# A change to a kernel

A Trainium2 kernel in raw Bass. Each change is traced through the code before it is run; then its result is given, and at the end why.

## The inputs

From the reference program:

~~~python
kernel_name = 'mk_gnn_resnorm_d4_gnn_r32_8f9b25'
~~~

The reference program's inputs, by name, type and shape:

~~~text
x: float32 [50000, 128]
src: int32 [25000]
dst: int32 [25000]
edge_attr_16: float32 [25000, 16]
L0_gnn_W_neigh: float32 [256, 128]
L0_gnn_b_neigh: float32 [128]
L1_gnn_W1: float32 [128, 128]
L1_gnn_W2: float32 [128, 128]
L2_gnn_Wl: float32 [512, 128]
L2_gnn_bl: float32 [512]
L2_gnn_Wr: float32 [512, 128]
L2_gnn_br: float32 [512]
L2_gnn_We: float32 [512, 16]
L2_gnn_att: float32 [4, 128]
L2_gnn_conv_bias: float32 [128]
L2_gnn_g1: float32 [128]
L2_gnn_beta1: float32 [128]
L2_gnn_W1: float32 [256, 128]
L2_gnn_b1: float32 [256]
L2_gnn_W2: float32 [128, 256]
L2_gnn_b2: float32 [128]
L2_gnn_g2: float32 [128]
L2_gnn_beta2: float32 [128]
L3_gnn_W1: float32 [128, 128]
L3_gnn_att_src1: float32 [2, 64]
L3_gnn_att_dst1: float32 [2, 64]
L3_gnn_b1: float32 [128]
L3_gnn_Wsk1: float32 [128, 128]
L3_gnn_bsk1: float32 [128]
L3_gnn_W2: float32 [128, 128]
L3_gnn_att_src2: float32 [2, 64]
L3_gnn_att_dst2: float32 [2, 64]
L3_gnn_b2: float32 [128]
L3_gnn_Wsk2: float32 [128, 128]
L3_gnn_bsk2: float32 [128]
~~~

## The kernel

This version passes the check below. Parts that the changes do not touch are left out, as marked.

~~~python
from contextlib import ExitStack
import numpy as np
import concourse.bass as bass
from concourse import mybir
F32, I32, F16, BF16, U16 = mybir.dt.float32, mybir.dt.int32, mybir.dt.float16, mybir.dt.bfloat16, mybir.dt.uint16
ALU, ACT, AX = mybir.AluOpType, mybir.ActivationFunctionType, mybir.AxisListType
P = 128
D = 128
NODES, EDGES = 50000, 25000
GB = 4
BLOCK = P * GB
SLOT = 6
NB = -(-NODES // BLOCK)
NPAD = NB * BLOCK
GC, SLOTS = 7, 4
TURN = GC * SLOTS
J = TURN * -(-EDGES // (P * TURN))
EPAD = P * J
TURNS = J // TURN
ROW = D + 4
HEADS, HD = 4, 4 * D
ATT_IN = 16
WD = 2 + ATT_IN
WS = 2
LOW = 256
HIGH = NPAD // LOW
# ... lines 27 to 29 left out
TILE = 2 * P
TILES = NPAD // TILE
RING, HOTS = 8, 3
BANK_BIT, ROW_BITS, HALF_WORDS = 28, 15, 4
STEPB = 6
WORDS = STEPB + 2
STEPS = -(-(TILES + J - 1) // (HOTS * STEPB)) * HOTS * STEPB
BATCHES = STEPS // STEPB
EQ = EPAD // TILE
EV, FED = 4, 20
SLICE, SLICES_IN = 6, 4
STEP_BLOCKS = [(b, min(P, STEPS - b)) for b in range(0, STEPS, P)]
OUT_STEPS = 85
# ... lines 43 to 48 left out
    def __init__(self, nc, name, freed=""):
        self.nc, self.name, self.stack, self.sems = nc, name, ExitStack(), []
        self.freed_names, self.freed = freed.split(), []
# ... lines 52 to 58 left out
    def sb(self, name, shape, dt=F32):
        return self.stack.enter_context(self.nc.sbuf_tensor(f"{self.name}_{name}", shape, dt))
    def ps(self, name, shape, dt=F32):
        return self.stack.enter_context(self.nc.psum_tensor(f"{self.name}_{name}", shape, dt))
    def sem(self, name):
        s = self.nc.alloc_semaphore(f"{self.name}_{name}")
        self.sems.append(s)
        return s
# ... lines 67 to 74 left out
    base, order = 0, False
def slot_sems(ph, name, slots=SLOT):
    sems = Slots(ph.sem(f"{name}{s}") for s in range(slots))
    if name in ph.freed_names:
        sems.base = 1
        ph.freed.append(sems)
    return sems
def order_sem(ph, name, per_turn=1):
# ... lines 83 to 85 left out
        sems.base = SLOT * per_turn
        ph.freed.append(sems)
    return sems
def done(engine, sems, turn, s, per_turn=1):
    if sems.order:
        engine.wait_ge(sems[s], (turn * SLOT + s + 1) * per_turn + sems.base)
        return
    engine.wait_ge(sems[s], (turn + 1) * per_turn + sems.base)
def free(engine, sems, turn, s, per_turn=1):
# ... lines 95 to 100 left out
def bank_free(engine, sems, turn, s, per_turn=1, banks=1):
# ... lines 102 to 111 left out
def constants(nc, keep, stack):
    def sb(name, shape, dt=F32):
        return stack.enter_context(nc.sbuf_tensor(name, shape, dt))
    keep.ident, keep.ones = sb("ident", [P, P]), sb("ones", [P, P])
    keep.ident_h, keep.ones_h = sb("ident_h", [P, P], F16), sb("ones_h", [P, P], F16)
    keep.tri_h, keep.iota_h = sb("tri_h", [P, P], F16), sb("iota_h", [P, LOW], F16)
    keep.ones_b, keep.ident_b = sb("ones_b", [P, P], BF16), sb("ident_b", [P, P], BF16)
    keep.eps, keep.minus_half, keep.minus_one = (sb(n, [P, GB]) for n in ("eps", "minus_half", "minus_one"))
    keep.node_of, keep.from_one, keep.chunk_no = sb("node_of", [P, TILE]), sb("from_one", [P, STEPS]), sb("chunk_no", [P, 2])
    keep.node_no = sb("node_no", [P, 2])
    with Phase(nc, "const") as ph:
# ... lines 123 to 125 left out
        with nc.Block() as block:
            @block.gpsimd
            def _(pool):
# ... lines 129 to 136 left out
                pool.affine_select(out=keep.ident[:, :], in_=keep.ident[:, :], compare_op=ALU.not_equal, fill=1.0,
                                   base=0, pattern=[[-1, P]], channel_multiplier=1).then_inc(shaped, 1)
                pool.affine_select(out=keep.tri_h[:, :], in_=keep.ones_h[:, :], compare_op=ALU.is_gt, fill=0.0,
                                   base=0, pattern=[[1, P]], channel_multiplier=-1).then_inc(shaped, 1)
            @block.vector
            def _(dve):
# ... lines 143 to 147 left out
                dve.tensor_copy(keep.iota_h[:, :], iota_i[:, :])
                dve.tensor_copy(keep.node_of[:, :], node_i[:, :])
                dve.tensor_copy(keep.from_one[:, :], from_one_i[:, :])
                dve.tensor_copy(keep.chunk_no[:, :], chunk_i[:, :])
                dve.tensor_scalar(keep.node_no[:, :], chunk_i[:, :], -1.0, None, ALU.add)
# ... lines 153 to 159 stand in the diff
        key_i = ph.sb("key_i", [P, J], I32)
        onehot = ph.sb("onehot", [P, SLOTS, GC, digits], F16)
        digs = ph.sb("digs", [P, SLOTS, GC])
        place = ph.sb("place", [P, SLOTS, GC])
        place_i = ph.sb("place_i", [P, SLOTS, GC], I32)
        pay_s = ph.sb("pay_s", [P, SLOTS, GC, words])
        junk = ph.sb("junk", [P, 4, digits])
        hist = ph.sb("hist", [P, digits], F16)
        zero_h = ph.sb("zero_h", [P, P], F16)
        one_row = ph.sb("one_row", [P, digits])
        upto = ph.sb("upto", [P, digits])
        base = ph.sb("base", [P, digits])
        banks = ph.ps("banks", [P, 8, 512])
        hist_ps, total_ps, before_ps = (banks[:, i, :] for i in range(3))
        run_ps = [banks[:, 3 + q, :] for q in range(4)]
        loaded, digit_ready = ph.sem("loaded"), ph.sem("digit_ready")
        chain = ph.sem("chain")
        digs_ready, hot_ready, hot_used = ph.sem("digs_ready"), ph.sem("hot_ready"), ph.sem("hot_used")
        hist_done, hist_read = ph.sem("hist_done"), ph.sem("hist_read")
        sums_done, base_ready = ph.sem("sums_done"), ph.sem("base_ready")
        digs2_ready, hot2_ready = ph.sem("digs2_ready"), ph.sem("hot2_ready")
        run_ready, ranked = ph.sem("run_ready"), ph.sem("ranked")
        placed, go = ph.sem("placed"), ph.sem("go")
# ... lines 183 to 189 stand in the diff
            @block.scalar
            def _(act):
                ph.free_slots(act)
            @block.vector
            def _(dve):
                dve.memset(zero_h[:, :], 0.0)
                dve.memset(one_row[:, :], 1.0)
                dve.sem_inc(hot_used, SLOTS)
                dve.sem_inc(ranked, 4)
                dve.memset(onehot[:, :], 0.0).then_inc(digit_ready, 1)
                dve.wait_ge(loaded, n_loads)
                dve.wait_ge(digit_ready, 1)
                dve.tensor_copy(key_i[:, :], pay[:, :, 0]).then_inc(chain, 1)
                dve.wait_ge(chain, 1)
                op, by = (ALU.logical_shift_right, LOW.bit_length() - 1) if high else (ALU.bitwise_and, LOW - 1)
                dve.tensor_scalar(key_i[:, :], key_i[:, :], by, None, op).then_inc(chain, 1)
# ... lines 206 to 208 left out
                def hot(turn, s, copied, made):
                    dve.tensor_copy(digs[:, s, :], dig[:, bass.ds(turn * TURN + s * GC, GC)]).then_inc(copied, 1)
                    dve.wait_ge(copied, turn * SLOTS + s + 1)
                    for k in range(GC):
                        ins = dve.tensor_scalar(onehot[:, s, k, :], keep.iota_h[:, 0:digits], digs[:, s, k:k + 1],
                                                None, ALU.is_equal)
                    ins.then_inc(made, 1)
# ... lines 216 to 242 left out
            def _(pe):
# ... lines 244 to 262 left out
                with pe.Fori(0, TURNS) as turn:
                    for c in range(TURN):
                        if c % GC == 1:
                            pe.wait_ge(hot2_ready, turn * SLOTS + c // GC + 1)
                        pe.wait_ge(ranked, turn * TURN + c + 1)
# ... lines 268 to 271 left out
                        ins.then_inc(run_ready, 1)
            @block.gpsimd
            def _(pool):
                with pool.Fori(0, TURNS) as turn:
                    for s in range(SLOTS):
                        pool.wait_ge(placed, turn * (2 * SLOTS) + 2 * s + 2)
                        pool.sem_inc(go, 1)
                        for k in range(GC):
                            pool.indirect_dma_start(
                                out=target, out_offset=bass.IndirectOffsetOnAxis(ap=place_i[:, s, k:k + 1], axis=0),
# ... lines 282 to 290 stand in the diff
        ends_in = ph.sem("ends_in")
        n = 16 if attr is not None else 0
        @block.sync
        def _(sp):
            keys = (dst, src) if attr is not None else (src, dst)
            for i, a in enumerate(keys):
                sp.dma_start(ends[:, i, :], a.rearrange("(p j) -> p j", p=P)).then_inc(ends_in, 16)
            if attr is not None:
                sp.dma_start(pay[:, :, 2:2 + ATT_IN], attr.rearrange("(p j) a -> p j a", p=P)).then_inc(loaded, 16)
        @block.gpsimd
        def _(pool):
            pool.wait_ge(ends_in, 32)
            pool.tensor_copy(pay[:, :, 0], ends[:, 0, :]).then_inc(loaded, 1)
            pool.tensor_copy(pay[:, :, 1], ends[:, 1, :]).then_inc(loaded, 1)
# ... lines 305 to 309 left out
        def _(sp):
            sp.dma_start(pay[:, :, :], rows.rearrange("(p j) w -> p j w", p=P)).then_inc(loaded, 16)
# ... lines 312 to 324 left out
    def sb(n, shape, dt=F32):
        return stack.enter_context(nc.sbuf_tensor(f"{name}_{n}", shape, dt))
# ... lines 327 to 332 left out
        e.key_i = sb("key_i", [P, J], I32)
# ... lines 334 to 343 left out
        ph = more.enter_context(Phase(nc, name + "t"))
        pay, key = ph.sb("pay", [P, J, words]), ph.sb("key", [P, J])
        after, before = ph.sb("after", [P, 1]), ph.sb("before", [P, 1])
# ... lines 347 to 351 left out
        loaded, chain, preset = ph.sem("loaded"), ph.sem("chain"), ph.sem("preset")
# ... lines 353 to 355 left out
        def _(act):
            act.dma_start(pay[:, :, :], view).then_inc(loaded, 16)
            act.wait_ge(preset, 2)
            act.dma_start(after[0:P - 1, :], view[1:P, 0, 0:1]).then_inc(loaded, 16)
            act.dma_start(before[1:P, :], view[0:P - 1, J - 1, 0:1]).then_inc(loaded, 16)
# ... lines 361 to 407 left out
        def _(pe):
            pe.wait_ge(diag_ready, 2)
            pe.matmul(spread[:, :, :], keep.ones[:, :], diag[:, :, :], start=True, stop=True).then_inc(spread_done, 1)
# ... lines 411 to 446 left out
    cand, whole, ends = ph.sb("cand", [P, heads, 2, P]), ph.sb("whole", [P, heads]), ph.sb("ends", [P, 2, heads])
# ... lines 448 to 450 left out
    def __init__(self, engine, sem, first):
        self.engine, self.sem, self.first, self.n = engine, sem, first, 0
# ... lines 453 to 456 left out
    def wait(self, place):
        self.engine.wait_ge(self.sem, self.first + place)
def fix_first(pool, e, agg, fixed, fix_in, fix_done, fix_out):
    bound, width = pool.to_reg(NPAD - 1), agg.shape[1]
    pool.indirect_dma_start(out=fixed[:, 0:width], out_offset=None, in_=agg,
                            in_offset=bass.IndirectOffsetOnAxis(ap=e.fix_i[:, 0:1], axis=0),
                            bounds_check=bound, oob_is_err=False).then_inc(fix_in, 16)
    pool.wait_ge(fix_done, 1)
    pool.indirect_dma_start(out=agg, out_offset=bass.IndirectOffsetOnAxis(ap=e.fix_i[:, 0:1], axis=0),
                            in_=fixed[:, 0:width], in_offset=None, bounds_check=bound,
                            oob_is_err=False).then_inc(fix_out, 16)
# ... lines 468 to 472 left out
        weighed, added, summed = ph.sem("weighed"), ph.sem("added"), ph.sem("summed")
# ... lines 474 to 516 left out
            def _(pe):
                pe.wait_ge(summed, groups)
                pe.matmul(carry_ps[:, 0:D], e.carry[:, :], rows[:, J - 1, 0:D], start=True, stop=True).then_inc(carried, 1)
def edge_sum(nc, keep, name, e, agg, prepare):
    out_width = agg.shape[1]
    with Phase(nc, name, freed="written") as ph:
# ... lines 523 to 526 left out
        scattered, written = slot_sems(ph, "scattered", SLOTS), slot_sems(ph, "written", SLOTS)
        step, summed = ph.sem("step"), ph.sem("summed")
# ... lines 529 to 531 left out
            def _(act):
                ph.free_slots(act)
            @block.sync
            def _(sp):
                pass_on(sp, scattered, written)
# ... lines 537 to 576 left out
            def _(pe):
                pe.wait_ge(summed, TURNS * SLOTS)
                pe.matmul(carry_ps[:, 0:D], e.carry[:, :], msg[:, SLOTS - 1, GC - 1, 0:D], start=True, stop=True)\
                    .then_inc(carried, 1)
def walk_tables(nc, keep, name, rows, words, stack, kept=None, krel_rows=None):
# ... lines 582 to 585 left out
    def sb(n, shape, dt=F32):
        return (stack if kept is None else kept).enter_context(nc.sbuf_tensor(f"{name}_{n}", shape, dt))
    e.other_i, e.krel = sb("other_i", [P, J], I32), sb("krel", [P, STEPS])
    e.table, e.close = sb("table", [1, BATCHES, WORDS], I32), sb("close", [1, TILES], I32)
    def lay_out(ph, block, banks, banks_free):
        pay, key_i = ph.sb("pay", [EQ, TILE, words]), ph.sb("key_i", [EQ, TILE], I32)
        high_i, low_i = ph.sb("high_i", [EQ, TILE], I32), ph.sb("low_i", [EQ, TILE], I32)
        high, low = ph.sb("high", [EQ, TILE], BF16), ph.sb("low", [EQ, TILE], BF16)
# ... lines 594 to 601 left out
        loaded, chain, marked, counted = ph.sem("loaded"), ph.sem("chain"), ph.sem("marked"), ph.sem("counted")
# ... lines 603 to 701 left out
    if krel_rows is not None:
        return e, lambda block, more, banks, banks_free: lay_out(more.enter_context(Phase(nc, name + "w")), block, banks, banks_free)
    with Phase(nc, name + "w") as ph:
        banks = ph.ps("banks", [P, 8, 512])
        with nc.Block() as block:
            lay_out(ph, block, banks, lambda pe: None)
# ... lines 708 to 714 stand in the diff
        ev = ph.sb("ev", [P, EV, 2, width])
        bank = ph.ps("bank", [P, RING * 512])
        got = [ph.sem(f"got{n}") for n in range(7)]
        ready, hot_ready, steps_done = ph.sem("ready"), ph.sem("hot_ready"), ph.sem("steps_done")
        begun, taken, cleared = ph.sem("begun"), ph.sem("taken"), ph.sem("cleared")
# ... lines 720 to 725 stand in the diff
                    pool.wait_ge(got[g % 7], 64 * (g // 7 + 1))
                    pool.sem_inc(ready, 1)
                for g in range(J // 4):
                    for c in range(4 * g, 4 * g + 4):
                        pool.indirect_dma_start(out=rows[:, c, 0:fetched], out_offset=None, in_=table,
                                                in_offset=bass.IndirectOffsetOnAxis(ap=e.other_i[:, c:c + 1], axis=0))\
                            .then_inc(got[g % 7], 16)
                    if g >= 2:
# ... lines 734 to 739 stand in the diff
                with dve.Fori(0, BATCHES // HOTS) as turn:
                    for s in range(HOTS):
                        dve.wait_ge(steps_done, turn * (HOTS * STEPB) + (s + 1) * STEPB)
                        for k in range(STEPB):
                            ins = dve.tensor_scalar(hot[:, s, k, :], keep.node_of[:, :],
                                                    e.krel[:, bass.ds(turn * (HOTS * STEPB) + s * STEPB + k, 1)], None, ALU.is_equal)
                        ins.then_inc(hot_ready, 1)
# ... lines 747 to 813 left out
    def __init__(self, width):
        self.width = width
# ... lines 816 to 828 left out
    def __init__(self, own):
        self.own = own
    def memory(self, ph):
        self.fed = ph.sb("fed", [P, FED, 2, ROW])
        self.loaded = [ph.sem(f"loaded{n}") for n in range(FED)]
# ... lines 834 to 857 left out
    def __init__(self, keep, xt, wl, bl_parts, alpha):
        self.keep, self.xt, self.wl, self.bl_parts, self.alpha = keep, xt, wl, bl_parts, alpha
# ... lines 860 to 862 left out
        copied, staged = ph.sem("copied"), ph.sem("alpha_staged")
# ... lines 864 to 923 left out
class Steps:
    def __init__(self, engine, sem, turn, per_turn):
        self.engine, self.sem, self.first, self.per_turn, self.n = engine, sem, turn * per_turn, per_turn, 0
    def __call__(self, ins):
        ins.then_inc(self.sem, 1)
        self.n += 1
    def wait(self):
        self.engine.wait_ge(self.sem, self.first + self.n)
# ... lines 932 to 945 left out
        ins = dve.bn_stats(stats[:, g, :], r[:, g, :])
# ... lines 947 to 951 left out
        ins = dve.bn_aggr(mv[:, g, :], stats[:, g, :])
# ... lines 953 to 969 left out
        ins = act.activation(out[:, g, 0:D], r[:, g, :], ACT.Identity, bias=shift[:, g:g + 1], scale=rstd[:, g:g + 1])
# ... lines 971 to 973 left out
        ins = dve.tensor_scalar(out[:, g, 0:D], r[:, g, :], mv[:, g, 0:1], rstd[:, g:g + 1], ALU.subtract, ALU.mult)
# ... lines 975 to 980 left out
def pipeline(engine, *stages, per_turn=SLOT, total=NB, written_out=False):
# ... lines 982 to 988 left out
    for turn in range(first):
        steps(turn, True)
    if written_out:
        for turn in range(first, total // per_turn):
            steps(turn, False)
    else:
        with engine.Fori(first, total // per_turn) as turn:
# ... lines 996 to 1002 stand in the diff
        ag = ph.sb("ag", [P, SLOT, GB, ROW])
        shift, q, part = ph.sb("shift", [P, SLOT, GB]), ph.sb("q", [P, SLOT, 2, GB]), ph.sb("part", [P, SLOT, GB])
        rq, ninths = ph.sb("rq", [P, SLOT, 2, GB]), ph.sb("ninths", [P, GB])
        counted, mixed, meaned, inverted = (slot_sems(ph, n) for n in ("counted", "mixed", "meaned", "inverted"))
        mean_steps, pool_step = ph.sem("mean_steps"), ph.sem("pool_step")
        o = ph.sb("o", [P, SLOT, GB, ROW])
        xt, at = ph.sb("xt", [P, SLOT, GB, P]), ph.sb("at", [P, SLOT, GB, P])
        stats, mv, rstd = ph.sb("stats", [P, SLOT, GB, 6]), ph.sb("mv", [P, SLOT, GB, 2]), ph.sb("rstd", [P, SLOT, GB])
# ... lines 1011 to 1013 left out
        chain, parts_split, parts_in = ph.sem("chain"), ph.sem("parts_split"), ph.sem("parts_in")
        weights, added = ph.sem("weights"), slot_sems(ph, "added")
        x_in, ag_in = slot_sems(ph, "x_in"), slot_sems(ph, "ag_in")
        stored = slot_sems(ph, "stored")
        turned, moved, y_ready, x1_ready, steps = (
# ... lines 1019 to 1024 stand in the diff
                sp.dma_start(wa[:, :], w[0:D, :]).then_inc(weights, 16)
                sp.dma_start(wb[:, :], w[D:2 * D, :]).then_inc(weights, 16)
                sp.dma_start(b[:, :], bias.unsqueeze(0)).then_inc(weights, 16)
# ... lines 1028 to 1031 left out
                def load(turn, s, used):
                    sp.wait_ge(turned[s], used)
                    sp.dma_start(ag[:, s], block_rows(agg, turn, s)).then_inc(ag_in[s], 16)
                    sp.wait_ge(y_ready[s], used)
                    sp.dma_start(xt[:, s], block_turned(x_turned, turn, s)).then_inc(x_in[s], 16)
                every_block(sp, load)
            @block.gpsimd
            def _(pool):
                pool.wait_ge(cleared, 2)
                def degree(turn, s):
                    st = Steps(pool, pool_step, turn * SLOT + s, 1)
                    done(pool, ag_in, turn, s, 16)
                    free(pool, sums_ready, turn, s)
                    free(pool, meaned, turn, s)
                    free(pool, added, turn, s)
                    pool.tensor_tensor(q[:, s, 0, :], ag[:, s, :, D], keep.ones[:, 0:GB], ALU.add).then_inc(counted[s], 1)
                    done(pool, counted, turn, s)
# ... lines 1049 to 1067 stand in the diff
                pe.wait_ge(parts_in, 16 * 3 * GB)
                def turn_over(turn, s):
# ... lines 1070 to 1074 left out
                def product(turn, s):
# ... lines 1076 to 1079 left out
                    for g in range(GB):
                        pe.matmul(y_ps[s % YBANKS][:, g, :], xt[:, s, g, :], wa[:, :], start=False, stop=False, skip_group_check=True)
                        ins = pe.matmul(y_ps[s % YBANKS][:, g, :], at[:, s, g, :], wb[:, :], start=False, stop=g == GB - 1,
                                        skip_group_check=True)
# ... lines 1084 to 1086 left out
            def _(act):
                ph.free_slots(act)
                act.wait_ge(cleared, 2)
                def apply(turn, s):
                    done(act, rstd_ready, turn, s)
                    free(act, stored, turn, s, 16)
                    done(act, meaned, turn, s)
# ... lines 1094 to 1099 stand in the diff
                    act.dma_start(block_rows(y1, turn, s), o[:, s]).then_inc(stored[s], 16)
                def move(turn, s):
# ... lines 1102 to 1108 stand in the diff
            def _(dve):
                dve.memset(ninths[:, :], 2.0 / 9.0).then_inc(cleared, 1)
                dve.memset(o[:, :, :, :], 0.0).then_inc(cleared, 1)
                dve.wait_ge(cleared, 2)
                link = linked(dve, chain)
# ... lines 1114 to 1116 left out
                dve.sem_inc(parts_split, 1)
                dve.sem_inc(w_ready, 1)
                def sums(turn, s):
# ... lines 1120 to 1124 left out
                    st.wait()
                    dve.sem_inc(steps, 1)
# ... lines 1127 to 1129 left out
                    st.wait()
                    dve.scalar_tensor_tensor(mv[:, s, :, 1], mv[:, s, :, 1], LN_EPS, q[:, s, 0, :], ALU.add, ALU.mult).then_inc(sums_ready[s], 1)
                def mean(turn, s):
# ... lines 1133 to 1135 left out
                    st.wait()
                    done(dve, counted, turn, s)
                    free(dve, inverted, turn, s)
                    st(dve.reciprocal(rq[:, s], q[:, s]))
# ... lines 1140 to 1146 stand in the diff
        near = ph.sb("near", [P, D])
        ys, ag = ph.sb("ys", [P, SLOT, GB, ROW]), ph.sb("ag", [P, SLOT, GB, D])
        xp, xt = ph.sb("xp", [P, SLOT, GB, D]), ph.sb("xt", [P, SLOT, GB, P])
        o = ph.sb("o", [P, SLOT, GB, D])
        stats, mv, rstd = ph.sb("stats", [P, SLOT, GB, 6]), ph.sb("mv", [P, SLOT, GB, 2]), ph.sb("rstd", [P, SLOT, GB])
        shift = ph.sb("shift", [P, SLOT, GB])
        t_ps = [ph.ps(f"t_ps{q}", [P, GB, P]) for q in range(BANKS)]
        y_ps = [ph.ps(f"y_ps{q}", [P, GB, D]) for q in range(YBANKS)]
        weights, chain, w_ready, w_turned, w_made = (ph.sem(n) for n in ("weights", "chain", "w_ready", "w_turned", "w_made"))
        y_in, ag_in, stored = slot_sems(ph, "y_in"), slot_sems(ph, "ag_in"), slot_sems(ph, "stored")
        xp_ready, turned, moved, y_ready, out_ready = (
            slot_sems(ph, n) for n in ("xp_ready", "turned", "moved", "y_ready", "out_ready"))
        sums_ready, rstd_ready, pool_step, steps = slot_sems(ph, "sums_ready"), slot_sems(ph, "rstd_ready"), ph.sem("pool_step"), ph.sem("steps")
        more = ph.stack.enter_context(ExitStack())
# ... lines 1161 to 1174 left out
                def deviation(turn, s):
                    st = Steps(pool, pool_step, turn * SLOT + s, 2)
                    done(pool, sums_ready, turn, s)
                    st(pool.tensor_tensor(rstd[:, s, :], mv[:, s, :, 1], keep.minus_half[:, :], ALU.pow))
                    st.wait()
                    st(pool.tensor_tensor(shift[:, s, :], mv[:, s, :, 0], rstd[:, s, :], ALU.mult))
                    st.wait()
                    pool.tensor_tensor(shift[:, s, :], shift[:, s, :], keep.minus_one[:, :], ALU.mult).then_inc(rstd_ready[s], 1)
# ... lines 1183 to 1270 left out
    def sb(name, shape, dt=F32):
        return stack.enter_context(nc.sbuf_tensor(f"gat2_{name}", shape, dt))
    g.wl, g.wr, g.att = sb("wl", [P, HD]), sb("wr", [P, HD]), sb("att", [P, HD])
    g.edge, g.bl_parts = sb("edge", [PARTS_IN, HD], BF16), sb("bl_parts", [3, HD], BF16)
    def lay_out(block, more):
        ph = more.enter_context(Phase(nc, "g2w"))
# ... lines 1277 to 1280 left out
        loaded, chain, summed, edge_in, spread = (ph.sem("loaded"), ph.sem("chain"), ph.sem("summed"), ph.sem("edge_in"),
                                                 ph.sem("spread"))
        @block.sync
        def _(sp):
            sp.dma_start(both[0:1, 0, :], w["bl"].unsqueeze(0)).then_inc(loaded, 16)
            sp.dma_start(both[0:1, 1, :], w["br"].unsqueeze(0)).then_inc(loaded, 16)
            sp.dma_start(we[:, :], w["We"]).then_inc(loaded, 16)
            sp.dma_start(conv[:, :], w["conv_bias"].unsqueeze(0)).then_inc(loaded, 16)
            sp.dma_start(g.wl[:, :], w["Wl"]).then_inc(edge_in, 16)
            sp.dma_start(g.wr[:, :], w["Wr"]).then_inc(edge_in, 16)
            sp.dma_start(g.att[:, :], w["att"].rearrange("h d -> (h d)").partition_broadcast(P)).then_inc(edge_in, 16)
            sp.dma_start(att[:, :, :], edges.rearrange("(p j) w -> p j w", p=P)[:, :, 2:WD]).then_inc(edge_in, 16)
# ... lines 1293 to 1319 left out
        rows = ph.sb("rows", [P, SLOTS, GC, 2, D])
# ... lines 1321 to 1325 left out
        junk = ph.sb("junk", [P, 2, HD])
        sums = ph.sb("sums", [P, 2, HEADS, GC])
# ... lines 1328 to 1338 left out
            def _(sp):
                for k in range(GB):
                    sp.dma_start(no_edges[:, k, :], conv_bias.partition_broadcast(P)).then_inc(biased, 16)
                sp.wait_ge(biased, 16 * GB)
                with sp.Fori(0, NB) as b:
                    sp.dma_start(agg.rearrange("(b p g) d -> b p g d", p=P, g=GB)[bass.ds(b, 1)].squeeze(0), no_edges[:, :, :])\
                        .then_inc(begun, 16)
                sp.wait_ge(begun, 16 * NB)
# ... lines 1347 to 1431 left out
def softmax(nc, keep, e, heads, logits, out, name, make_logits=None, top=None, total=None):
# ... lines 1433 to 1435 left out
        chain, ready, done = ph.sem("chain"), ph.sem("ready"), ph.sem("done")
# ... lines 1437 to 1454 left out
            def _(act):
                act.wait_ge(ready, 1)
                act.activation(out, logits, ACT.Exp).then_inc(done, 1)
            @block.tensor
            def _(pe):
                for n in range(2):
                    spread_ends(pe, keep, heads, mem[1], mem[5], mem[6], mem[7], 2 * heads * (n + 1))
def gatv2_edges(nc, keep, e, g, w, x, agg):
    with ExitStack() as stack:
        xt = stack.enter_context(nc.sbuf_tensor("xt_kept", [P, J * P], F32))
        logits = stack.enter_context(nc.sbuf_tensor("logits", [P, HEADS, J], F32))
        alpha = stack.enter_context(nc.sbuf_tensor("alpha", [P, HEADS, J], F32))
# ... lines 1467 to 1471 left out
        def sb(n, shape):
            return stack.enter_context(nc.sbuf_tensor(f"{name}_{n}", shape, F32))
        rows, a_dst = sb("rows", [P, J, ROW]), sb("a_dst", [P, GAT_HEADS, J])
# ... lines 1475 to 1478 left out
            hot = ph.sb("hot", [P, 2, 2, SLICE * P], BF16)
            found, turned = ph.sb("found", [P, GAT_HEADS, STEPS]), ph.sb("turned", [P, GAT_HEADS, len(STEP_BLOCKS), P])
            ordered = ph.sb("ordered", [EQ, GAT_HEADS, 2, P])
            banks = ph.ps("banks", [P, 8, 512])
            got = [ph.sem(f"got{n}") for n in range(7)]
            loaded, node_ready, split, parts_ready = (ph.sem(n) for n in ("loaded", "node_ready", "split", "parts_ready"))
            krel_in, hot_ready, hot_used = [ph.sem(f"krel_in{n}") for n in range(SLICES_IN)], ph.sem("hot_ready"), ph.sem("hot_used")
            part_sum, found_ready, turn_ready, moved = (ph.sem(n) for n in ("part_sum", "found_ready", "turn_ready", "moved"))
            summed, in_order, stored, a_in = (ph.sem(n) for n in ("summed", "in_order", "stored", "a_in"))
# ... lines 1488 to 1583 left out
                def _(act):
                    act.wait_ge(turn_ready, 1)
                    for a in range(GAT_HEADS):
                        for b, (_, n) in enumerate(STEP_BLOCKS):
                            act.activation(turned[0:n, a, b, :], banks[0:n, 5 + a, b * P:(b + 1) * P], ACT.Copy).then_inc(moved, 1)
                    act.wait_ge(summed, 1)
                    act.activation(ordered[:, :, :, :].rearrange("q a h r -> q (a h r)"), banks[0:EQ, 7, :], ACT.Copy).then_inc(in_order, 1)
# ... lines 1591 to 1617 left out
        shift = [ph.sb(f"shift{i}", [P, SLOT, GB]) for i in range(3)]
        stats = [ph.sb(f"stats{i}", [P, SLOT, GB, 6]) for i in range(3)]
        mv, rstd = [ph.sb(f"mv{i}", [P, SLOT, GB, 2]) for i in range(3)], [ph.sb(f"rstd{i}", [P, SLOT, GB]) for i in range(3)]
# ... lines 1621 to 2168 left out
                def _(act):
                    act.wait_ge(ready, 1)
                    act.activation(exps[:, :, :], vals[:, :, :], ACT.Exp).then_inc(raised, 1)
                    act.wait_ge(turned, 1)
                    for i in range(GAT_HEADS):
                        act.activation(by_half(share[:, i, :]), turned_share(i), ACT.Copy)
# ... lines 2175 to 2185 left out
                def _(sp):
                    sp.wait_ge(out_ready, 1)
                    sp.dma_start(shares_edges.rearrange("a (p j) -> p a j", p=P), out[:, :, :]).then_inc(stored, 16)
                    sp.wait_ge(stored, 16)
                    sp.dma_start(back[:, :, :], shares_edges.rearrange("a (q r) -> q a r", q=EQ)).then_inc(loaded, 16)
# ... lines 2191 to 2222 left out
            def _(pool):
                for i in range(STEPS):
                    if i % STEPB == 0:
                        pool.wait_ge(steps_done, i + STEPB)
                    ins = pool.tensor_scalar(hot[:, i // STEPB % HOTS, i % STEPB, :], keep.node_of[:, :], e.krel[:, i:i + 1], None,
                                             ALU.is_equal)
                    if i % STEPB == STEPB - 1:
                        ins.then_inc(hot_ready, 1)
# ... lines 2231 to 2284 left out
                def take_root(turn, s):
                    upto(act, together, turn, s)
                    act.activation(root[:, s % SLOT, :], mv[:, s % SLOT, :, 1], ACT.Sqrt, bias=keep.eps[:, 0:1]).then_inc(rooted, 1)
# ... lines 2288 to 2349 left out
            def _(sp):
                sp.dma_start(key[:, :], view).then_inc(loaded, 16)
                sp.dma_start(raw[:, :, :], attr.rearrange("(p j) a -> p j a", p=P)).then_inc(attr_in, 16)
                sp.dma_start(ends[:, :], src.rearrange("(p j) -> p j", p=P)).then_inc(ends_in, 16)
                sp.wait_ge(preset, 1)
                sp.dma_start(after_i[0:P - 1, :], view[1:P, 0:1]).then_inc(loaded, 16)
# ... lines 2356 to 2366 left out
            def _(pe):
                pe.wait_ge(counted, 1)
                pe.matmul(total_ps[:, :], keep.ones[:, :], count[:, :], start=True, stop=True).then_inc(summed, 1)
            @block.gpsimd
            def _(pool):
                pool.wait_ge(loaded, 32)
                pool.wait_ge(ends_in, 16)
                pool.tensor_copy(pay[:, :, 0], key[:, :]).then_inc(laid, 1)
                pool.tensor_copy(pay[:, :, 1], ends[:, :]).then_inc(laid, 1)
            @block.scalar
            def _(act):
                act.wait_ge(attr_in, 16)
                act.activation(pay[:, :, 2:WD], raw[:, :, :], ACT.Copy).then_inc(laid, 1)
                act.wait_ge(laid, 3)
                act.dma_start(target.rearrange("(p j) w -> p j w", p=P), pay[:, :, :]).then_inc(stored, 16)
                act.wait_ge(stored, 16)
def gnn(nc, x, x_turned, src, dst, attr, sage, gcn, gat2, gat, out):
# ... lines 2384 to 2393 left out
    with ExitStack() as stack:
# ... lines 2395 to 2397 left out
        lay_out_sorted(nc, keep, src, dst, attr, by_dst[1], descents)
        unsorted = nc.values_load(descents[0:1, 0:1], min_val=0, max_val=EPAD)
        with nc.If(unsorted > 0):
            sort_pass(nc, keep, "d1", WD, LOW, False, load_edges(nc, src, dst, attr), by_dst[0])
            sort_pass(nc, keep, "d2", WD, HIGH, True, load_sorted(by_dst[0]), by_dst[1])
# ... lines 2403 to 2416 stand in the diff
        with ExitStack() as att_stack:
            to_dst.att = att_stack.enter_context(nc.sbuf_tensor("edge_att", [P, J, ATT_IN], F32))
            g, lay_out_weights = gatv2_weights(nc, keep, att_stack, gat2, by_dst[1], to_dst.att)
            node_gcn(nc, keep, y1, z2, (gcn["W1"], gcn["W2"]), GCN_BETA, x2, lay_out_weights)
# ... lines 2421 to 2424 left out
        with nc.sbuf_tensor("h_rows", [P, J, ROW], F32) as rows, nc.sbuf_tensor("share", [P, GAT_HEADS, J], F32) as share:
# ... lines 2426 to 2456 left out
~~~

## The check

Each version is built for the chip and then run in the instruction-level simulator with its race detector on. The run must end, and the outputs must be finite and agree with the reference within bounds. A version can fail by a data race, a semaphore race, a deadlock, NaN or inf, wrong values, a read of memory that it has not written, or a refusal by the build. The simulator fills memory that was never written with NaN and refuses most reads of bytes that still belong to an earlier tile.

## Change 1, to the kernel above

~~~diff
--- before.py
+++ after.py
@@ -153,7 +153,7 @@
                 dve.wait_ge(shaped, 1)
                 dve.tensor_copy(keep.ident_h[:, :], keep.ident[:, :])
                 dve.tensor_copy(keep.ident_b[:, :], keep.ident[:, :])
-def sort_pass(nc, keep, name, words, digits, high, load, target, beside=None):
+def sort_pass(nc, keep, name, words, digits, high, load, target):
     with Phase(nc, name, freed="written") as ph:
         pay = ph.sb("pay", [P, J, words])
         dig = ph.sb("dig", [P, J])
@@ -183,7 +183,6 @@
         scattered, written = slot_sems(ph, "scattered", SLOTS), slot_sems(ph, "written", SLOTS)
         with nc.Block() as block:
             n_loads = load(block, ph, pay, loaded)
-            more = ph.stack.enter_context(ExitStack())
             @block.sync
             def _(sp):
                 pass_on(sp, scattered, written)
@@ -282,9 +281,6 @@
                                 in_=pay_s[:, s, k, :], in_offset=None).then_inc(scattered[s], 16)
                 for s in range(SLOTS):
                     done(pool, scattered, TURNS - 1, s, 16 * GC)
-            if beside is not None:
-                with nc.allow_non_contiguous_dma(reason="one word of an edge's payload"):
-                    beside(block, more, banks, lambda pe: pe.wait_ge(ranked, J + 4))
 def load_edges(nc, src, dst, attr):
     def load(block, ph, pay, loaded):
         ends = ph.sb("ends", [P, 2, J], I32)
@@ -708,7 +704,129 @@
     return e
 def tile_rows(a, turn, k):
     return a.rearrange("(b p h) d -> b p h d", p=P, h=2)[bass.ds(turn * TILE_TURN + k, 1)].squeeze(0)
-def walk(nc, keep, name, e, rows, table, summed, out, start):
+EARLY = 112
+class BySource:
+    def __init__(self, nc, stack, src, dst, target):
+        self.ends, self.target = (src, dst), target
+        self.pay = stack.enter_context(nc.sbuf_tensor("by_src_pay", [P, J, WS], F32))
+        self.place_i = stack.enter_context(nc.sbuf_tensor("by_src_place_i", [P, J], I32))
+    def rank(self, nc, keep, ph, block, banks):
+        digits, pay = HIGH, self.pay
+        ends = ph.sb("ends", [P, WS, J], I32)
+        dig, key_i = ph.sb("dig", [P, J]), ph.sb("key_i", [P, J], I32)
+        onehot, digs = ph.sb("onehot", [P, SLOTS, GC, digits], F16), ph.sb("digs", [P, SLOTS, GC])
+        place, junk = ph.sb("place", [P, SLOTS, GC]), ph.sb("junk", [P, 4, digits])
+        hist, zero_h = ph.sb("hist", [P, digits], F16), ph.sb("zero_h", [P, P], F16)
+        one_row, total, base = ph.sb("one_row", [P, digits]), ph.sb("total", [P, digits]), ph.sb("base", [P, digits])
+        hist_ps, total_ps, before_ps = (banks[:, i, :] for i in range(3))
+        run_ps = [banks[:, 3 + q, :] for q in range(4)]
+        ends_in, loaded, digit_ready, chain = (ph.sem(n) for n in ("ends_in", "loaded", "digit_ready", "chain"))
+        digs_ready, first_hot, hot_used = ph.sem("digs_ready"), ph.sem("first_hot"), ph.sem("hot_used")
+        hist_done, hist_read, sums_done, base_ready = (ph.sem(n) for n in ("hist_done", "hist_read", "sums_done", "base_ready"))
+        digs2_ready, hot2_ready = ph.sem("digs2_ready"), ph.sem("hot2_ready")
+        run_ready, ranked, self.placed = ph.sem("run_ready"), ph.sem("ranked"), ph.sem("placed")
+        self.scattered = [ph.sem(f"scattered{n}") for n in range(7)]
+        @block.sync
+        def _(sp):
+            for i, a in enumerate(self.ends):
+                sp.dma_start(ends[:, i, :], a.rearrange("(p j) -> p j", p=P)).then_inc(ends_in, 16)
+        @block.scalar
+        def _(act):
+            act.wait_ge(ends_in, 16 * WS)
+            for i in range(WS):
+                act.activation(pay[:, :, i], ends[:, i, :], ACT.Copy).then_inc(loaded, 1)
+        @block.vector
+        def _(dve):
+            dve.memset(zero_h[:, :], 0.0)
+            dve.memset(one_row[:, :], 1.0)
+            dve.sem_inc(hot_used, SLOTS)
+            dve.sem_inc(ranked, 4)
+            dve.memset(onehot[:, :], 0.0).then_inc(digit_ready, 1)
+            dve.wait_ge(ends_in, 16 * WS)
+            dve.wait_ge(digit_ready, 1)
+            dve.tensor_scalar(key_i[:, :], ends[:, 0, :], LOW.bit_length() - 1, None, ALU.logical_shift_right).then_inc(chain, 1)
+            dve.wait_ge(chain, 1)
+            dve.tensor_copy(dig[:, :], key_i[:, :]).then_inc(chain, 1)
+            dve.wait_ge(chain, 2)
+            def hot(turn, s, copied, made):
+                dve.tensor_copy(digs[:, s, :], dig[:, bass.ds(turn * TURN + s * GC, GC)]).then_inc(copied, 1)
+                dve.wait_ge(copied, turn * SLOTS + s + 1)
+                for k in range(GC):
+                    ins = dve.tensor_scalar(onehot[:, s, k, :], keep.iota_h[:, 0:digits], digs[:, s, k:k + 1],
+                                            None, ALU.is_equal)
+                ins.then_inc(made, 1)
+            with dve.Fori(0, TURNS) as turn:
+                for s in range(SLOTS):
+                    dve.wait_ge(hot_used, turn * SLOTS + s + 1)
+                    hot(turn, s, digs_ready, first_hot)
+            dve.wait_ge(hist_done, 1)
+            dve.tensor_copy(hist[:, :], hist_ps[:, 0:digits]).then_inc(hist_read, 1)
+            dve.memset(onehot[:, SLOTS - 1, :, :], 0.0).then_inc(chain, 1)
+            dve.wait_ge(sums_done, 1)
+            dve.tensor_tensor_scan(total[:, :], one_row[:, :], total_ps[:, 0:digits], 0.0, ALU.mult, ALU.add).then_inc(chain, 1)
+            dve.wait_ge(chain, 4)
+            dve.tensor_tensor(base[:, :], total[:, :], total_ps[:, 0:digits], ALU.subtract).then_inc(chain, 1)
+            dve.wait_ge(chain, 5)
+            dve.tensor_tensor(base[:, :], base[:, :], before_ps[:, 0:digits], ALU.add).then_inc(base_ready, 1)
+            with dve.Fori(0, TURNS) as turn:
+                for s in range(SLOTS):
+                    hot(turn, s, digs2_ready, hot2_ready)
+                    dve.wait_ge(hot2_ready, turn * SLOTS + s + 1)
+                    for k in range(GC):
+                        c = s * GC + k
+                        dve.wait_ge(run_ready, turn * TURN + c + 1)
+                        dve.tensor_tensor_reduce(junk[:, c % 4, :], onehot[:, s, k, :], run_ps[c % 4][:, 0:digits],
+                                                 1.0, 0.0, ALU.mult, ALU.add, place[:, s, k:k + 1]).then_inc(ranked, 1)
+                    dve.wait_ge(ranked, turn * TURN + (s + 1) * GC + 4)
+                    dve.tensor_copy(self.place_i[:, bass.ds(turn * TURN + s * GC, GC)], place[:, s, :]).then_inc(self.placed, 1)
+        @block.tensor
+        def _(pe):
+            pe.wait_ge(digit_ready, 1)
+            pe.matmul(hist_ps[:, 0:digits], zero_h[:, :], keep.iota_h[:, 0:digits], start=True, stop=False,
+                      skip_group_check=True)
+            with pe.Fori(0, TURNS) as turn:
+                for s in range(SLOTS):
+                    pe.wait_ge(first_hot, turn * SLOTS + s + 1)
+                    for k in range(GC):
+                        ins = pe.matmul(hist_ps[:, 0:digits], keep.ident_h[:, :], onehot[:, s, k, :],
+                                        start=False, stop=False, skip_group_check=True)
+                    ins.then_inc(hot_used, 1)
+            pe.matmul(hist_ps[:, 0:digits], zero_h[:, :], keep.iota_h[:, 0:digits], start=False, stop=True,
+                      skip_group_check=True).then_inc(hist_done, 1)
+            pe.wait_ge(hist_read, 1)
+            pe.matmul(total_ps[:, 0:digits], keep.ones_h[:, :], hist[:, :], start=True, stop=True)
+            pe.matmul(before_ps[:, 0:digits], keep.tri_h[:, :], hist[:, :], start=True, stop=True).then_inc(sums_done, 1)
+            pe.wait_ge(base_ready, 1)
+            for q in range(4):
+                pe.matmul(run_ps[q][:, 0:digits], keep.ident[:, :], base[:, :], start=True, stop=False,
+                          skip_group_check=True)
+            with pe.Fori(0, TURNS) as turn:
+                for c in range(TURN):
+                    if c % GC == 1:
+                        pe.wait_ge(hot2_ready, turn * SLOTS + c // GC + 1)
+                    pe.wait_ge(ranked, turn * TURN + c + 1)
+                    for b in range(c - 4, c):
+                        b = b % TURN
+                        ins = pe.matmul(run_ps[c % 4][:, 0:digits], keep.ident_h[:, :], onehot[:, b // GC, b % GC, :],
+                                        start=False, stop=False, skip_group_check=True)
+                    ins.then_inc(run_ready, 1)
+            pe.wait_ge(ranked, J + 4)
+        self.loaded = loaded
+    def scatter(self, pool, c, landed):
+        return pool.indirect_dma_start(out=self.target, out_offset=bass.IndirectOffsetOnAxis(ap=self.place_i[:, c:c + 1], axis=0),
+                                       in_=self.pay[:, c, :], in_offset=None).then_inc(landed, 16)
+    def scatter_early(self, pool):
+        pool.wait_ge(self.loaded, WS)
+        for c in range(EARLY):
+            pool.wait_ge(self.placed, c // GC + 1)
+            self.scatter(pool, c, self.scattered[c // 4 % 7])
+            if c % 4 == 3 and c >= 11:
+                g = c // 4 - 2
+                pool.wait_ge(self.scattered[g % 7], 64 * (g // 7 + 1))
+        for g in (EARLY // 4 - 2, EARLY // 4 - 1):
+            pool.wait_ge(self.scattered[g % 7], 64 * (g // 7 + 1))
+        pool.wait_ge(self.placed, J // GC)
+def walk(nc, keep, name, e, rows, table, summed, out, start, by_source=None):
     width, fetched = out.shape[1], table.shape[1]
     with Phase(nc, name) as ph:
         hot = ph.sb("hot", [P, HOTS, STEPB, TILE])
@@ -720,6 +838,8 @@
         stored = [ph.sem(f"stored{k}") for k in range(EV)]
         start.memory(ph)
         with nc.Block() as block:
+            if by_source is not None:
+                by_source.rank(nc, keep, ph, block, bank[:, :].rearrange("p (b w) -> p b w", b=RING))
             @block.gpsimd
             def _(pool):
                 def landed(g):
@@ -734,6 +854,8 @@
                         landed(g - 2)
                 landed(J // 4 - 2)
                 landed(J // 4 - 1)
+                if by_source is not None:
+                    by_source.scatter_early(pool)
             @block.vector
             def _(dve):
                 start.prepare(dve, rows)
@@ -996,7 +1118,7 @@
             steps(turn, False)
     for turn in range(total // per_turn, -(-(total + most) // per_turn)):
         steps(turn, True)
-def node_sage(nc, keep, x_turned, agg, w, bias, y1):
+def node_sage(nc, keep, x_turned, agg, w, bias, y1, by_source):
     with Phase(nc, "n0", freed="turned added stored y_ready x1_ready sums_ready meaned inverted") as ph:
         wa, wb, b, b_rest = ph.sb("wa", [P, D]), ph.sb("wb", [P, D]), ph.sb("b", [1, D]), ph.sb("b_rest", [1, D])
         bias_part, bias_parts = [ph.sb(f"bias_part{i}", [1, D], BF16) for i in range(3)], ph.sb("bias_parts", [3, GB, D], BF16)
@@ -1019,6 +1141,8 @@
             slot_sems(ph, "turned"), slot_sems(ph, "moved"), slot_sems(ph, "y_ready"), slot_sems(ph, "x1_ready"), ph.sem("steps"))
         sums_ready, rstd_ready, cleared, norm_step = (
             slot_sems(ph, "sums_ready"), slot_sems(ph, "rstd_ready"), ph.sem("cleared"), ph.sem("norm_step"))
+        rooted, root = slot_sems(ph, "rooted"), ph.sb("root", [P, SLOT, GB])
+        sorted_in = [ph.sem(f"sorted_in{n}") for n in range(8)]
         with nc.Block() as block:
             @block.sync
             def _(sp):
@@ -1049,19 +1173,18 @@
                     st(pool.tensor_tensor(part[:, s, :], q[:, s, 0, :], ninths[:, :], ALU.mult))
                     st.wait()
                     pool.tensor_tensor(part[:, s, :], part[:, s, :], keep.ones[:, 0:GB], ALU.add).then_inc(mixed[s], 1)
-                def deviation(turn, s):
-                    st = Steps(pool, norm_step, turn * SLOT + s, 2)
-                    done(pool, sums_ready, turn, s)
-                    st(pool.tensor_tensor(rstd[:, s, :], mv[:, s, :, 1], keep.minus_half[:, :], ALU.pow))
-                    st.wait()
-                    st(pool.tensor_tensor(shift[:, s, :], mv[:, s, :, 0], rstd[:, s, :], ALU.mult))
-                    st.wait()
-                    pool.tensor_tensor(shift[:, s, :], shift[:, s, :], keep.minus_one[:, :], ALU.mult).then_inc(rstd_ready[s], 1)
                 def factor(turn, s):
                     done(pool, mixed, turn, s)
                     free(pool, stored, turn, s, 16)
                     pool.tensor_tensor(o[:, s, :, D + 1], part[:, s, :], q[:, s, 0, :], ALU.mult).then_inc(added[s], 1)
-                pipeline(pool, (0, degree), (4, deviation), (4, factor))
+                def sort(turn, s):
+                    k = turn * SLOT + s
+                    c = k + EARLY
+                    if k >= 8 and c - 8 < J:
+                        pool.wait_ge(sorted_in[k % 8], 16 * (k // 8))
+                    if c < J:
+                        by_source.scatter(pool, c, sorted_in[k % 8])
+                pipeline(pool, (0, degree), (4, factor), (0, sort), written_out=True)
             @block.tensor
             def _(pe):
                 pe.wait_ge(w_ready, 1)
@@ -1094,6 +1217,9 @@
                     act.activation(o[:, s, :, D], rq[:, s, 0, :], ACT.Copy)
                     act.activation(o[:, s, :, D + 2], rq[:, s, 0, :], ACT.Copy, scale=81.0).then_inc(inverted[s], 1)
                     norm_act(act, y_ps[s % YBANKS], rstd[:, s], shift[:, s], o[:, s]).then_inc(x1_ready[s], 1)
+                def take_root(turn, s):
+                    done(act, sums_ready, turn, s)
+                    act.activation(root[:, s, :], mv[:, s, :, 1], ACT.Sqrt).then_inc(rooted[s], 1)
                 def store(turn, s):
                     done(act, x1_ready, turn, s)
                     done(act, added, turn, s)
@@ -1102,7 +1228,7 @@
                     done(act, turned, turn, s)
                     free(act, y_ready, turn, s)
                     act.activation(at[:, s], at_ps[s % BANKS][:, :, :], ACT.Copy).then_inc(moved[s], 1)
-                pipeline(act, (2, move), (5, apply), (5, store))
+                pipeline(act, (2, move), (4, take_root), (5, apply), (5, store))
                 for s in range(SLOT):
                     done(act, stored, last_turn(s), s, 16)
             @block.vector
@@ -1140,7 +1266,14 @@
                     st.wait()
                     dve.tensor_tensor(ag[:, s, :, 0:D], ag[:, s, :, 0:D], rq[:, s, 1, :].unsqueeze(2).broadcast_to([P, GB, D]),
                                       ALU.mult).then_inc(meaned[s], 1)
-                pipeline(dve, (1, mean), (4, sums))
+                def invert(turn, s):
+                    st = Steps(dve, norm_step, turn * SLOT + s, 1)
+                    done(dve, rooted, turn, s)
+                    st(dve.reciprocal(rstd[:, s, :], root[:, s, :]))
+                    st.wait()
+                    dve.scalar_tensor_tensor(shift[:, s, :], mv[:, s, :, 0], -1.0, rstd[:, s, :], ALU.mult, ALU.mult)\
+                        .then_inc(rstd_ready[s], 1)
+                pipeline(dve, (1, mean), (4, sums), (5, invert))
 def node_gcn(nc, keep, y1, agg, w, beta, x2, beside):
     with Phase(nc, "n1", freed="xp_ready turned y_ready sums_ready stored out_ready") as ph:
         w1, w2, wm, mix_t = ph.sb("w1", [P, D]), ph.sb("w2", [P, D]), ph.sb("wm", [P, D]), ph.sb("mix_t", [P, D])
@@ -2403,14 +2536,17 @@
         to_dst, lay_out_edges = edge_tables(nc, keep, "e", by_dst[1], WD, stack, True)
         with ExitStack() as walk_stack:
             on_dst, lay_out_walk = walk_tables(nc, keep, "d", by_dst[1], WD, None, stack, krel_rows)
-            def tables_on_dst(block, more, banks, banks_free):
-                lay_out_walk(block, more, banks, banks_free)
-                lay_out_edges(block, more, banks)
-            sort_pass(nc, keep, "s2", WS, HIGH, True, load_edges(nc, src, dst, None), by_src, tables_on_dst)
+            with Phase(nc, "t") as ph, ExitStack() as more, nc.allow_non_contiguous_dma(reason="one word of an edge's payload"):
+                banks = ph.ps("banks", [P, 8, 512])
+                with nc.Block() as block:
+                    lay_out_walk(block, more, banks, lambda pe: None)
+                    lay_out_edges(block, more, banks)
+            with ExitStack() as source_stack:
+                by_source = BySource(nc, source_stack, src, dst, by_src)
+                with nc.sbuf_tensor("x_rows", [P, J, ROW], F32) as rows:
+                    walk(nc, keep, "e0", on_dst, rows, x, ROW, agg_dst, FromZero(ROW), by_source)
+                node_sage(nc, keep, x_turned, agg_dst, sage["W"], sage["b"], y1, by_source)
             on_src = walk_tables(nc, keep, "s", by_src, WS, walk_stack)
-            with nc.sbuf_tensor("x_rows", [P, J, ROW], F32) as rows:
-                walk(nc, keep, "e0", on_dst, rows, x, ROW, agg_dst, FromZero(ROW))
-            node_sage(nc, keep, x_turned, agg_dst, sage["W"], sage["b"], y1)
             with nc.sbuf_tensor("y_rows", [P, J, ROW], F32) as rows:
                 walk(nc, keep, "e1a", on_src, rows, y1, D, m1, FromRows(y1))
                 walk(nc, keep, "e1b", on_src, rows, m1, D, z2, FromScaledRows(m1))
~~~

### Trace

Step 1. Hunks in diff order.
- `sort_pass` loses `beside`, its `more` stack and the `beside(...)` call.
- New `BySource`: `pay` [P,J,2] and `place_i` [P,J]. `rank` adds sync, scalar, vector and tensor code using seven of the walk's eight PSUM banks. `scatter` and `scatter_early` run on Pool.
- `walk` gains `by_source`; `rank` comes before the walk's own code and `scatter_early` after the Pool gathers.
- `node_sage` gains `rooted`, `root` and `sorted_in[8]`. Pool loses `deviation` and gains `sort`, with `written_out=True`. ACT gains `take_root` at lag 4, DVE gains `invert` at lag 5.
- In `gnn` the tables move to a phase "t", the `s2` pass goes, and `on_src` is built after `node_sage`.

Step 2. Constants. TURN = 28 and 25000/3584 rounds up to 7, so J = 196, TURNS = 7 and EPAD = 25088. NB = 98, NPAD = 50176, HIGH = 196, STEPS = 396, BATCHES = 66.

Step 3. Phase "t". The removed wait was `pe.wait_ge(ranked, J + 4)`, which protected banks shared with the sort. The phase now owns a fresh `banks` and no rank runs there, so `lambda pe: None` removes nothing that is needed. `more` closes before `ph`, so inner phases end inside the outer one.

Step 4. Names in phase e0. The walk has hot, ev, bank, got, ready, hot_ready, steps_done, begun, taken, cleared and stored. Rank uses `first_hot` instead of `hot_ready`; its other names differ too. `FromZero.memory` is left out. `self.placed` is set by `rank`, which is called before the Pool block that reads it.

Step 5. Rank, first loop. `hot_used` starts at 4. Turn 0 waits for 1..4; turn 1 slot 0 waits for 5, PE's first increment, so no slot is overwritten while PE reads it. Turn 6 slot 3 waits for 28, reached as 4+24. `hist_done` follows the last matmul. `zero_h` and `one_row` are set before the memset that raises `digit_ready`, on the same in-order engine.

Step 6. The `chain` counts: shift 1, copy 2, memset of slot 3 makes 3, scan 4 (wait 4), subtract 5 (wait 5), then the add raises `base_ready`. Is the onehot memset safe against PE? It follows `wait_ge(hist_done, 1)`, so yes. The scan and the later adds each have at most one PSUM tensor input. `hist` in F16 holds at most 196, which is exact.

Step 7. Rank, second loop. PE c=0 of turn 0 waits ranked>=1 (it holds 4) and reads b=24..27, the zeroed slot 3. c=1 waits hot2_ready>=1 and reads 25,26,27,0. c=4 waits ranked>=5, the first real rank, before writing `run_ps[0]` again, so PE and DVE never meet in a bank. In a middle trip, turn 3 c=8, PE waits hot2_ready>=14 and reads b=4..7. At the end c=27 of turn 6 waits 196, met by 4+192. Can DVE overwrite slot 0 in the next turn too early? Its last reader is c=10, and DVE has waited `run_ready` up to c=27. Slot 3 is last read by c=3 of the next turn, and DVE reaches it after c=20. `junk` reuse at c+4 is ordered through `run_ready`, which followed `ranked` of c. `placed` ends at 28.

Step 8. Does the walk touch PSUM banks still used by rank? PE ends rank with `pe.wait_ge(ranked, J + 4)`, so every DVE read of `run_ps` is over. The `hist_ps`, `total_ps` and `before_ps` reads are covered by `hist_read` and `base_ready`. The walk's own ACT, PE and `cleared` code is left out. If some other engine cleared `bank` early there would be a race, but no printed line does so.

Step 9. Data to sort. `self.ends = (src, dst)` matches the old key order for `attr is None`. ACT copies int32 to F32, values near 50000 being exact, and raises `loaded` to 2 = WS. The digit is src >> 8, as before. Rank equals the digit base, plus lower partitions, plus earlier columns: a permutation of the rows.

Step 10. `scatter_early`, c = 0..111. c=0 waits placed>=1; c=111 waits 16. At c=11 it waits scattered[0]>=64; at c=111 g=25 waits scattered[4]>=64*4. Semaphore g%7 gets group g+7 only after group g was waited for, and every wait asks for the full count. Groups 26 and 27 close after the loop, then `placed` 28. Could this deadlock? Rank waits for nothing from Pool, and Pool's gathers come first without waiting on rank, so it proceeds.

Step 11. `sort` in `node_sage`. `written_out=True` makes the printed loop pass Python integers, so `k >= 8` and `c:c + 1` are plain. k=0 scatters c=112. k=8 waits sorted_in[0]>=16 first. k=83 scatters c=195. k=91: 91+104=195<196, so it waits sorted_in[3]>=176, and k=3,11,..,83 gives 11 increments, 176. k=92 and above does nothing. All 84 late columns land before the phase ends, and `walk_tables(... by_src ...)` comes after. `place_i` and `pay` stay live in `source_stack`, and Pool had waited for both.

Step 12. `take_root` and `invert`. The value is the same: (var+eps)*q, Sqrt, reciprocal, then shift = mean * -1 * rstd. `norm_step` uses first = k, one increment, wait k+1; the only other user was removed. The operands are SBUF tensors starting at partition 0. The Trainium skill gives Sqrt a measured error of 58 ULP (ScalarE: Activation LUTs), harmless for a norm.

Step 13. Reuse of `root`, `mv`, `rstd` and `shift`. ACT writes root for k+6 after sums_ready of k+6, raised by DVE after invert(k) in its program order. DVE rewrites mv after invert(k) waited `rooted`, so ACT's read is over. DVE rewrites rstd for k+6 after rooted(k+6), which ACT raises after apply(k): step k+10 against k+5. Removing Pool's `deviation` leaves no wait on Pool alone, since `degree` and `factor` carry their own waits.

Step 14. Cycle search. At step i, ACT apply(i-5) needs DVE invert(i-5), behind sums(i-4), needing PE product(i-4). That needs move(i-4), ACT step i-2, and a y bank freed by apply(i-4-YBANKS). With YBANKS of 2 or more that is apply(i-6) or older, already issued. With one bank it would close a cycle; the value is in a line left out, but `s % YBANKS` over a list points to several. take_root(i-4) on ACT needs sums(i-4), on DVE ahead of invert(i-5), and invert(i-5) needs take_root(i-5) of ACT step i-1. No cycle appears. Pool's sort waits only for DMAs.

Step 15. Space in e0: rows 103488 B, hot 18432, ev 4224, rank about 20.5 KB, BySource 2352, constants about 5.5 KB, walk tables about 11.6 KB. This is near 166 KB before the edge tables, against roughly 208 KiB. `node_sage` is far smaller.

Step 16. Weighing. No printed line gives a fault. The riskiest new access is the walk's use of `bank` right after rank, closed by `pe.wait_ge(ranked, J + 4)`; next is the late scatter's tail, closed by the k=84..91 waits in `sort`. What remains open is the unseen walk code and YBANKS. The forecast is that the version passes.

Verdict before the run: it passes the check (chance of passing: 82 in 100).

### Result

The version passed the check. It also gave the right result on a Trainium2 chip.

## Why change 1 passed

A near version failed with a semaphore race:

~~~text
SemaphoreRace: Pool (I-6095) waits for semaphore $200 n0_sorted_in >= 16, which can be met by Pool (I-5980) (incremented it to 16) and also by Pool (I-6091) (incremented it to 144): on hardware the wait may pass after either.
~~~

From that version to this one:

~~~diff
--- before.py
+++ after.py
@@ -1143,5 +1143,5 @@
             slot_sems(ph, "sums_ready"), slot_sems(ph, "rstd_ready"), ph.sem("cleared"), ph.sem("norm_step"))
         rooted, root = slot_sems(ph, "rooted"), ph.sb("root", [P, SLOT, GB])
-        sorted_in = ph.sem("sorted_in")
+        sorted_in = [ph.sem(f"sorted_in{n}") for n in range(8)]
         with nc.Block() as block:
             @block.sync
@@ -1181,10 +1181,9 @@
                     k = turn * SLOT + s
                     c = k + EARLY
+                    if k >= 8 and c - 8 < J:
+                        pool.wait_ge(sorted_in[k % 8], 16 * (k // 8))
                     if c < J:
-                        by_source.scatter(pool, c, sorted_in)
-                    if 8 <= k and c - 8 < J:
-                        pool.wait_ge(sorted_in, 16 * (k - 7))
+                        by_source.scatter(pool, c, sorted_in[k % 8])
                 pipeline(pool, (0, degree), (4, factor), (0, sort), written_out=True)
-                pool.wait_ge(sorted_in, 16 * (J - EARLY))
             @block.tensor
             def _(pe):
~~~

The easiest place to break was the late scatter in `node_sage`, where up to eight indirect DMAs are in flight. Column k uses `sorted_in[k % 8]`, and before that semaphore is used again Pool executes `pool.wait_ge(sorted_in[k % 8], 16 * (k // 8))`. Each wait therefore asks for everything issued so far on its semaphore: 16 at k=8, where only k=0 has used `sorted_in[0]`, and 176 at k=91, after the eleven scatters k=3, 11, ..., 83 on `sorted_in[3]`. The waits at k=84 to 91 drain all eight before the phase ends.

The near version put every scatter on one semaphore and waited for `16 * (k - 7)` after issuing scatter k. At k=8 nine scatters had been issued, worth 144, and the wait asked for 16. The message names exactly these values: I-5980 raised it to 16, I-6091 to 144, and I-6095 waited for 16.

The rule comes from the message and from the Trainium skill's DMA page: increments from several DMAs in flight can together fill a count, so a partial count need not name a finished DMA. One semaphore per slot in flight, waited to its full count, removes that. The near version's final wait for `16 * (J - EARLY)` was a full count, but it could not mend the earlier partial waits.

The trace in hindsight. Step 11 decided it: it counted the waits on `sorted_in` at k=8 and k=91 and concluded that all 84 late columns land before the phase ends; step 16 named the drain at k=84 to 91. Step 10 stated the principle for the sister semaphores `scattered`, that each is reused only after a wait for its full count; step 11 applied it without saying why eight semaphores are needed.

Steps 8 and 14 leaned on lines left out: the walk's first use of `bank`, and the value of `YBANKS`. Step 15 left the edge tables out of its sum. The pass settles that the build found space, that the race detector reported no race on `bank`, and that no cycle formed. The right result on the chip is a separate observation.

To carry over. When a change adds a rolling window of DMAs, list for each wait every DMA already issued on that semaphore, and check that the wait asks for their full sum, or that every increment it leaves out is ordered after those it counts. Then check that the last waits drain every semaphore before the written data is read.
